# A change to a kernel

A Trainium2 kernel in raw Bass. Each change is traced through the code before it is run; then its result is given, and at the end why.

## The inputs

From the reference program:

~~~python
kernel_name = 'mk_decoder_postln_d1_seqx_r8_4095b5'
~~~

The reference program's inputs, by name, type and shape:

~~~text
x: float32 [64, 128, 128]
ctx_1024: float32 [64, 120, 128]
L0_attn_Wq: float32 [128, 128]
L0_attn_bq: float32 [128]
L0_attn_Wk: float32 [128, 128]
L0_attn_bk: float32 [128]
L0_attn_Wv: float32 [128, 128]
L0_attn_bv: float32 [128]
L0_attn_Wo: float32 [128, 128]
L0_attn_bo: float32 [128]
L0_xattn_ln_m_g: float32 [128]
L0_xattn_ln_m_b: float32 [128]
L0_xattn_ln_l_g: float32 [128]
L0_xattn_ln_l_b: float32 [128]
L0_xattn_Wq: float32 [128, 1024]
L0_xattn_Wkv: float32 [128, 2048]
L0_xattn_Wout: float32 [1024, 128]
L0_ffn_gate_w: float32 [8, 128]
L0_ffn_w_gate: float32 [8, 128, 176]
L0_ffn_w_up: float32 [8, 128, 176]
L0_ffn_w_down: float32 [8, 176, 128]
L0_ffn_sw_gate: float32 [128, 352]
L0_ffn_sw_up: float32 [128, 352]
L0_ffn_sw_down: float32 [352, 128]
~~~

## The kernel

This version passes the check below. Parts that the changes do not touch are left out, as marked.

~~~python
from contextlib import ExitStack
import concourse.bass as bass
from concourse import mybir
F32 = mybir.dt.float32
F32R = mybir.dt.float32r
ALU = mybir.AluOpType
ACT = mybir.ActivationFunctionType
AX = mybir.AxisListType.X
P = 128
EXPERTS = 8
B = 64
S = 128
D = 128
C = 120
H = 16
EPS = 1e-5
def wait(engine, semaphore, count):
    if not isinstance(count, int) or count > 0:
        engine.wait_ge(semaphore, count)
# ... lines 20 to 24 left out
def pipelined(engine, step, count=B, head=4, tail=4):
# ... lines 26 to 31 left out
class Room:
    def __init__(self, nc, stack, tag):
        self.nc, self.stack, self.tag = nc, stack, tag
    def sbuf(self, name, shape, dtype=F32):
        return self.stack.enter_context(self.nc.sbuf_tensor(f"{self.tag}_{name}", shape, dtype))
    def psum(self, name, shape):
        return self.stack.enter_context(self.nc.psum_tensor(f"{self.tag}_{name}", shape, F32))
    def sem(self, name):
        return self.stack.enter_context(self.nc.semaphore(f"{self.tag}_{name}"))
def constants(nc, ident, tri):
    with ExitStack() as stack:
        room = Room(nc, stack, "const")
# ... lines 44 to 55 left out
class LaterWeights:
    def __init__(self, nc, stack, gains, w_q, w_kv, w_out, gate_w, w_gate, w_up, w_down, sw_gate, sw_up, sw_down):
        room = Room(nc, stack, "w")
        I = w_q.shape[1]
# ... lines 60 to 66 left out
        self.gain = room.sbuf("gain", [P, 4])
# ... lines 68 to 76 left out
    def load(self, sp):
# ... lines 78 to 81 left out
        for n, g in enumerate(gains):
            sp.dma_start(self.gain[:, n:n + 1], g.rearrange("(d o) -> d o", o=1)).then_inc(self.gains_loaded, 16)
        sp.dma_start(self.gw_rows[:], gate_w).then_inc(self.gains_loaded, 16)
        for n, (w, sw) in enumerate(((w_gate, sw_gate), (w_up, sw_up))):
# ... lines 86 to 97 left out
BATCHES = len(PER)
# ... lines 99 to 105 left out
FIRST_ROW = [sum(BATCH_ROWS[:n]) for n in range(BATCHES + 1)]
PER_CLOSE = EXPERTS + max(SPARE)
WIDTH = D + 4
GROUP = 4
# ... lines 110 to 119 left out
def batch_of(pair):
    return max(n for n in range(BATCHES) if pair * 2 >= FIRST[n])
class Slots:
    def __init__(self, nc, stack, later):
        room = Room(nc, stack, "slots")
# ... lines 125 to 158 left out
        self.mom = room.sbuf("mom", [P, 2, 2])
# ... lines 160 to 165 left out
        self.before = room.sbuf("before", [P, P], F32R)
        self.ones = room.sbuf("ones", [P, P], F32R)
# ... lines 168 to 182 left out
        self.xT_psum, self.xT_ready = room.sem("xT_psum"), room.sem("xT_ready")
# ... lines 184 to 186 left out
        self.mom_ready, self.vare_ready, self.rstd_ready = room.sem("mom_ready"), room.sem("vare_ready"), room.sem("rstd_ready")
    def deviation(self, pool, n):
        pool.wait_ge(self.mom_ready, n * 2 + 2)
        self.nc.gpsimd.tensor_scalar(self.vare[:], self.mom[:, :, 1], EPS, None, ALU.add).then_inc(self.vare_ready, 1)
        pool.wait_ge(self.vare_ready, n + 1)
        self.nc.gpsimd.tensor_tensor(self.rstd[:], self.vare[:], self.half[:, 0:2], ALU.pow).then_inc(self.rstd_ready, 1)
    def normalise(self, pool, n, u):
        pool.wait_ge(self.rstd_ready, n + 1)
        wait(pool, self.scattered[n % 2], n // 2 * 64)
        self.nc.gpsimd.tensor_scalar(self.staged[:, n % 2, 0, u, 0:D], self.hsum[:, u, :], self.mom[:, u, 0:1],
                                     self.rstd[:, u:u + 1], ALU.subtract, ALU.mult).then_inc(self.staged_ready, 1)
    def keep(self, pool, X, n):
        pool.wait_ge(self.staged_ready, n * 2 + 2)
        self.nc.gpsimd.tensor_copy(X[:, n * 2 * D:(n + 1) * 2 * D].rearrange("p (u d) -> p u d", u=2),
# ... lines 201 to 206 left out
    def scatter(self, pool, n, c, u):
        pool.wait_ge(self.twin_ready, n * 2 + 2)
        pool.wait_ge(self.routed, (n + 1) * STEPS)
        self.nc.gpsimd.indirect_dma_start(self.rows, bass.IndirectOffsetOnAxis(self.slot[:, n % 2, c, u:u + 1], 0),
# ... lines 211 to 220 left out
    def turned_rows(self, act, bank, n):
        act.wait_ge(self.xT_psum, n + 1)
# ... lines 223 to 228 left out
    def turn_rows(self, pe, bank, ident, n):
# ... lines 230 to 232 left out
        last.then_inc(self.xT_psum, 1)
# ... lines 234 to 239 left out
    def ranks(self, pe, bank, n):
        pe.wait_ge(self.routed, n * STEPS + RANK_STEP - 1)
        at = 3 * S
        self.nc.tensor.matmul(bank[:, at:at + 3 * EXPERTS], self.ones[:], self.picked[:, 0:3].rearrange("p k e -> p (k e)"),
# ... lines 244 to 246 left out
    def route(self, dve, bank, n, first_k, end_k):
        v = self.nc.vector
        par = n % 2
        base = self.base[:, batch_of(n)]
        top, z, at, two, den, inv_den, second = (self.col[:, k, :] for k in range(7))
        indices = self.index[:].unsqueeze(1).broadcast_to([P, 2, EXPERTS])
# ... lines 253 to 255 left out
        def across(column):
            return column.unsqueeze(2).broadcast_to([P, 2, EXPERTS])
# ... lines 258 to 260 left out
        for k in range(first_k, end_k):
# ... lines 262 to 270 left out
            elif k == 1:
                done = v.tensor_tensor(shifted[:], logit, across(top), ALU.subtract)
# ... lines 273 to 278 left out
            elif k == 3:
                done = v.tensor_reduce(z, score[:], AX, ALU.add)
            elif k == 4:
                done = v.tensor_tensor(equal[:], score[:], across(top), ALU.is_equal)
            elif k in (5, 11):
                done = v.scalar_tensor_tensor(order[:], equal[:], TOP, indices, ALU.mult, ALU.add)
# ... lines 285 to 288 left out
            elif k == 8:
                done = v.scalar_tensor_tensor(rest[:], chosen[:, 0], -4.0, score[:], ALU.mult, ALU.add)
# ... lines 291 to 294 left out
            elif k == 14:
                done = v.tensor_tensor(picked[:, 1:4:2], chosen[:, 0], chosen[:, 1], ALU.add)
            elif k == 15:
                done = v.tensor_tensor(picked[:, 2], picked[:, 1].bitcast(F32), picked[:, 3].bitcast(F32), ALU.add)
            elif k == 16:
                done = v.tensor_tensor(two, top, second, ALU.add)
            elif k == 17:
                done = v.tensor_tensor(place[:], rank, base.unsqueeze(1).broadcast_to([P, 2, EXPERTS]),
                                       ALU.add)
            elif k == 18:
                done = v.tensor_tensor(base, base, grown, ALU.add)
            elif k == 19:
                done = v.tensor_tensor(taken[:], chosen[:], place[:].unsqueeze(1).broadcast_to([P, 2, 2, EXPERTS]),
                                       ALU.mult)
            elif k == 20:
                done = v.tensor_reduce(goes[:], taken[:], AX, ALU.add)
# ... lines 311 to 313 left out
            elif k == 22:
                done = v.scalar_tensor_tensor(den, z, 1e-20, two, ALU.mult, ALU.add)
            elif k == 23:
                done = v.reciprocal(inv_den, den)
            else:
                if k == 24:
                    dve.wait_ge(self.staged_ready, n * 2 + 2)
                done = v.scalar_tensor_tensor(staged[:, par, k - 24, :, D + 1], (top, second)[k - 24], ROUTE_SCALE,
                                              inv_den, ALU.mult, ALU.mult)
            done.then_inc(routed, 1)
    def table(self, dve, n, k):
        v = self.nc.vector
        blocks, per, after = BLOCKS[n], PER[n], n * TABLE
# ... lines 327 to 336 left out
        elif k == 2:
            done = v.tensor_scalar(count, base, 1.0 / P, -FIRST_ROW[n] / P, ALU.mult, ALU.add)
        elif k == 3:
            done = v.scalar_tensor_tensor(count, number[:, 0:EXPERTS], -REGION[n] / P, count, ALU.mult, ALU.add)
        elif k == 4:
            done = v.tensor_tensor(over, count.unsqueeze(2).broadcast_to([1, EXPERTS, per]),
                                   number[:, 0:per].unsqueeze(1).broadcast_to([1, EXPERTS, per]), ALU.is_gt)
        elif k == 5:
            done = v.tensor_reduce(needed, over, AX, ALU.add)
        elif k == 6:
            done = v.tensor_tensor(self.upto, number[:, 0:EXPERTS].unsqueeze(2).broadcast_to([1, EXPERTS, EXPERTS]),
                                   number[:, 0:EXPERTS].unsqueeze(1).broadcast_to([1, EXPERTS, EXPERTS]), ALU.is_ge)
        elif k == 7:
            done = v.tensor_tensor(self.summed, needed.unsqueeze(1).broadcast_to([1, EXPERTS, EXPERTS]), self.upto, ALU.mult)
        elif k == 8:
            done = v.tensor_reduce(until, self.summed, AX, ALU.add)
        elif k == 9:
            done = v.tensor_scalar(skip, needed, float(-P), float(REGION[n]), ALU.mult, ALU.add)
        elif k == 10:
            done = v.tensor_tensor(passed, number[:, 0:blocks].unsqueeze(2).broadcast_to([1, blocks, EXPERTS]),
                                   until.unsqueeze(1).broadcast_to([1, blocks, EXPERTS]), ALU.is_ge)
        elif k == 11:
            done = v.tensor_reduce(found[:, 0], passed, AX, ALU.add)
        elif k == 12:
            done = v.tensor_tensor(passed, passed, skip.unsqueeze(1).broadcast_to([1, blocks, EXPERTS]), ALU.mult)
        elif k == 13:
            done = v.tensor_reduce(found[:, 1], passed, AX, ALU.add)
        elif k == 14:
            done = v.tensor_scalar(found[:, 0], found[:, 0], float(EXPERTS - 1), None, ALU.min)
        elif k == 15:
            done = v.tensor_copy(self.expert_of[:, where], found[:, 0])
        elif k == 16:
            done = v.scalar_tensor_tensor(found[:, 1], number[:, 0:blocks], float(P), found[:, 1], ALU.mult, ALU.add)
        elif k == 17:
            done = v.tensor_scalar(found[:, 1], found[:, 1], float(FIRST_ROW[n]), None, ALU.add)
        else:
            done = v.tensor_copy(self.row_of[:, where], found[:, 1])
        done.then_inc(self.table_ready, 1)
    def close_regions(self, sp, rows, n):
        at = FIRST_ROW[n] + EXPERTS * REGION[n]
        sp.dma_start(self.rows[at:at + SPARE[n] * P, :].rearrange("(k p) w -> p k w", p=P),
                     rows[:, EXPERTS:EXPERTS + SPARE[n], :]).then_inc(self.tails_stored[n], 16)
        for e in range(EXPERTS):
            end = sp.value_load(self.end_of[0:1, n, e:e + 1], min_val=0, max_val=FIRST_ROW[BATCHES] - P)
            sp.dma_start(self.rows[bass.ds(end, P), :], rows[:, e, :]).then_inc(self.tails_stored[n], 16)
    def load_rows(self, sp, q):
        for i in range(q * SET, min((q + 1) * SET, TOTAL)):
            row = sp.value_load(self.row_of[0:1, i:i + 1], min_val=0, max_val=FIRST_ROW[BATCHES] - P)
            sp.dma_start(self.x_rows[:, i % RING, :], self.rows[bass.ds(row, P), :]).then_inc(self.rows_loaded[q % LOADS], 16)
    def load_all(self, sp, g):
        for n in range(2):
            sp.dma_start(self.all_xT[:, g % 2, n * 2 * S:(n + 1) * 2 * S], self.turned[g * 2 + n]
                         ).then_inc(self.all_loaded[g % 2], 16)
    def store_turned(self, sp, n):
        sp.wait_ge(self.xT_ready, n + 1)
        sp.dma_start(self.turned[n], self.xT[:, n % 2, :]).then_inc(self.turned_stored[n % 2], 16)
def linear_attention(nc, X, lat, ident, tri, x, weights, biases, later):
    E = D // H
    NE = E + 1
    QK = 2 * D
    PAIRS = B // 2
    CHUNKS = (0, 1, 4, 8, 16, 24)
    LOW = 32
    ROWS = 64
    with ExitStack() as stack:
        room = Room(nc, stack, "lin")
        w_rows = room.sbuf("w_rows", [P, 4, D])
        w = room.sbuf("w", [P, 4 * D])
        b_qk = room.sbuf("b_qk", [ROWS, 2, QK])
        b_qk_parts = room.sbuf("b_qk_parts", [ROWS, 2, QK], F32R)
        b_v = room.sbuf("b_v", [D, 1])
# ... lines 408 to 413 stand in the diff
        mag = room.sbuf("mag", [P, 2 * QK])
        dec = room.sbuf("dec", [P, 2 * QK])
        log = room.sbuf("log", [P, 2 * QK])
        qk = room.sbuf("qk", [P, 2, 2, QK])
        kv = room.sbuf("kv", [P, 2, E, H, E])
        prod = room.sbuf("prod", [P, 2, NE, H, E])
        numden = room.sbuf("numden", [P, 2, 2, NE, H])
        inv = room.sbuf("inv", [P, 2, 2, H])
        att = room.sbuf("att", [P, 2, H, E])
# ... lines 423 to 428 stand in the diff
        half = room.sbuf("half", [P, 4])
        nlat = room.sbuf("nlat", [P, 2, 2, D])
        ps_t = room.psum("ps_t", [P, 512])
        ps_qk = room.psum("ps_qk", [P, 512])
        ps_vy = room.psum("ps_vy", [P, 512])
        ps_cum = room.psum("ps_cum", [P, 2, 1024])
        ps_den = room.psum("ps_den", [P, 512])
        w_loaded, bqk_loaded, bvo_loaded = room.sem("w_loaded"), room.sem("bqk_loaded"), room.sem("bvo_loaded")
        x_loaded = [room.sem(f"x_loaded{n}") for n in range(len(CHUNKS))]
        lat_stored = [room.sem(f"lat_stored{n}") for n in range(2)]
        wT_psum, wT_ready = room.sem("wT_psum"), room.sem("wT_ready")
        set_ready = room.sem("set_ready")
        b_hi_ready, b_lo_ready = room.sem("b_hi_ready"), room.sem("b_lo_ready")
        xT_psum, xT_ready = room.sem("xT_psum"), room.sem("xT_ready")
        aT_psum, aT_ready = room.sem("aT_psum"), room.sem("aT_ready")
        qk_psum, vy_psum = room.sem("qk_psum"), room.sem("vy_psum")
        pos_ready, v_ready = room.sem("pos_ready"), room.sem("v_ready")
        wide_ready, bias_psum, bias_ready = room.sem("wide_ready"), room.sem("bias_psum"), room.sem("bias_ready")
        mag_ready, dec_ready, log_ready = room.sem("mag_ready"), room.sem("dec_ready"), room.sem("log_ready")
        qk_ready, kv_ready = room.sem("qk_ready"), room.sem("kv_ready")
# ... lines 449 to 455 stand in the diff
        block = stack.enter_context(nc.Block())
        def here(s):
            return there(s, PAIRS)
        def rows_of(dram, s, rows):
            return dram[bass.ds(s * 2, 2), rows, :].rearrange("b s d -> s b d")
        @block.sync
        def _(sp):
            def load_chunk(n):
                first, end = CHUNKS[n] * 2, (CHUNKS + (PAIRS,))[n + 1] * 2
                sp.dma_start(X[:, first * D:end * D].rearrange("s (b d) -> s b d", d=D),
                             x[first:end].rearrange("b s d -> s b d")).then_inc(x_loaded[n], 16)
            for n, weight in enumerate(weights):
                sp.dma_start(w_rows[:, n, :], weight).then_inc(w_loaded, 16)
            for n in range(len(CHUNKS)):
                load_chunk(n)
            def step(t, par):
                s5 = t - 5
                if here(s5):
                    sp.wait_ge(nlat_ready, s5 * 2 + 2)
                    sp.dma_start(rows_of(lat, s5, slice(0, S)), nlat[:, 1 - par]).then_inc(lat_stored[1 - par], 16)
                if isinstance(t, int) and t == 5:
                    later.load(sp)
            pipelined(sp, step, PAIRS, 6, 6)
            for par in range(2):
                sp.wait_ge(lat_stored[par], 16 * PAIRS // 2)
        @block.gpsimd
        def _(pool):
# ... lines 483 to 502 stand in the diff
                        wait(pool, cum_psum, s1 * 2 - 1 + u)
                        k_u = qk[:, 1 - par, u, D:QK].rearrange("p (h d) -> p h d", h=H)
                        v_u = v[:, 1 - par, u].rearrange("p (h e) -> p e h", h=H)
                        nc.gpsimd.tensor_tensor(kv[:, u], k_u.unsqueeze(1).broadcast_to([P, E, H, E]),
                                                v_u.unsqueeze(3).broadcast_to([P, E, H, E]), ALU.mult
                                                ).then_inc(kv_ready, 1)
                if here(s2):
                    pool.wait_ge(inv_ready, s2 + 1)
                    wait(pool, aT_psum, s2)
                    nc.gpsimd.tensor_tensor(att[:].rearrange("p u h e -> p u e h"), numden[:, par, :, 0:E, :],
                                            inv[:, par].unsqueeze(2).broadcast_to([P, 2, E, H]), ALU.mult
                                            ).then_inc(att_ready, 1)
            pipelined(pool, step, PAIRS, 6, 4)
        @block.scalar
        def _(act):
            act.wait_ge(set_ready, 1)
            for row in (0, LOW):
                for n in range(2):
                    act.dma_start(b_qk[row:row + 1, :, n * D:(n + 1) * D],
                                  biases[n].rearrange("(o u d) -> o u d", o=1, u=1).broadcast_to([1, 2, D])
                                  ).then_inc(bqk_loaded, 16)
            act.dma_start(b_v[:], biases[2].rearrange("(d o) -> d o", o=1)).then_inc(bvo_loaded, 16)
            act.dma_start(b_o[:], biases[3].rearrange("(o d) -> o d", o=1).broadcast_to([P, D])).then_inc(bvo_loaded, 16)
            nc.scalar.preload_act_table_set("natural_log_exp_and_others")
            act.wait_ge(wT_psum, 1)
            nc.scalar.copy(w[:], ps_t[:]).then_inc(wT_ready, 1)
            def step(t, par):
                s3, s4 = t - 3, t - 4
                if here(t):
                    act.wait_ge(xT_psum, t + 1)
                    nc.scalar.copy(turned[:, 0:2, :], ps_t[:, 0:2 * S]).then_inc(xT_ready, 1)
                def normalise(out, rows, column, ready):
# ... lines 535 to 540 stand in the diff
                        normalise(nlat[:, par, u, :], res[:, par, u, :], 2 + u, nlat_ready)
                    for u in range(2):
                        normalise(X[:, bass.ds((s4 * 2 + u) * D, D)], res[:, par, u, :], u, x1_ready)
                if here(s3):
                    act.wait_ge(aT_psum, s3 + 1)
                    nc.scalar.copy(turned[:, 2:4, :], ps_t[:, 2 * S:4 * S]).then_inc(aT_ready, 1)
                if here(t):
                    act.wait_ge(qk_psum, t + 1)
                    wait(act, dec_ready, t)
                    nc.scalar.activation(mag[:], ps_qk[:], ACT.Abs).then_inc(mag_ready, 1)
                    act.wait_ge(mag_ready, t + 1)
                    wait(act, log_ready, t)
                    nc.scalar.activation(dec[:], mag[:], ACT.Exp, scale=-1.0).then_inc(dec_ready, 1)
                    wait(act, qk_ready, t - 1)
                    nc.scalar.activation(pos[:, par], ps_qk[:], ACT.Relu).then_inc(pos_ready, 1)
                    act.wait_ge(dec_ready, t + 1)
                    wait(act, qk_ready, t)
                    nc.scalar.activation(log[:], dec[:], ACT.Ln, bias=1.0).then_inc(log_ready, 1)
                    act.wait_ge(vy_psum, t + 1)
                    wait(act, sum_ready, s3 + 1)
                    wait(act, kv_ready, t * 2 - 2)
                    nc.scalar.copy(v[:, par].rearrange("p u d -> p (u d)"), ps_vy[:, 0:2 * D]).then_inc(v_ready, 1)
            pipelined(act, step, PAIRS, 4, 4)
        @block.vector
        def _(dve):
            dve.wait_ge(bqk_loaded, 64)
            nc.vector.tensor_copy(b_qk_parts[:], b_qk[:]).then_inc(b_hi_ready, 1)
            dve.wait_ge(b_hi_ready, 1)
            low = slice(LOW, LOW + 1)
            nc.vector.tensor_tensor(b_qk_parts[low], b_qk[low], b_qk_parts[low].bitcast(F32), ALU.subtract
                                    ).then_inc(b_lo_ready, 1)
            dve.wait_ge(bvo_loaded, 32)
# ... lines 573 to 578 stand in the diff
                q = qk[:, par, u, 0:D].rearrange("p (o f) -> p o f", o=1).broadcast_to([P, E, D])
                nc.vector.tensor_tensor(prod[:, u, 0:E].rearrange("p e h d -> p e (h d)"),
# ... lines 581 to 587 stand in the diff
                    dve.wait_ge(log_ready, s1 + 1)
# ... lines 589 to 601 stand in the diff
                                            ps_den[:, 0:2 * D].rearrange("p (u f) -> p u f", u=2), qk[:, par, :, 0:D],
                                            ALU.mult).then_inc(den_taken, 1)
                    dve.wait_ge(den_taken, s2 + 1)
                    wait(dve, att_ready, s2 - 1)
# ... lines 606 to 612 stand in the diff
                                            ).then_inc(sum_ready, 1)
                if here(s2):
                    dve.wait_ge(numden_ready, s2 + 1)
                    nc.vector.reciprocal(inv[:, par], numden[:, par, :, E, :]).then_inc(inv_ready, 1)
                if here(s3):
                    wait_apart(dve, b_lo_ready, (sum_ready, s3 + 1), (mom_ready, s3 * 2))
# ... lines 619 to 633 stand in the diff
            pe.wait_ge(w_loaded, 64)
            for n in range(4):
                last = nc.tensor.transpose(ps_t[:, n * D:(n + 1) * D], w_rows[:, n, :], ident[:])
            last.then_inc(wT_psum, 1)
            pe.wait_ge(wT_ready, 1)
            pe.wait_ge(b_lo_ready, 1)
            pe.wait_ge(wide_ready, 1)
            nc.tensor.matmul(ps_den[:, 0:D], b_v_wide[:], w[:, 3 * D:4 * D], start=True, stop=True).then_inc(bias_psum, 1)
            pe.wait_ge(set_ready, 3)
            def turn_rows(t):
                wait(pe, aT_ready, t - 3)
                if t in CHUNKS:
                    pe.wait_ge(x_loaded[CHUNKS.index(t)], 16)
                for u in range(2):
                    last = nc.tensor.transpose(ps_t[:, u * S:(u + 1) * S], X[:, (t * 2 + u) * D:(t * 2 + u + 1) * D],
                                               ident[:])
                last.then_inc(xT_psum, 1)
            turn_rows(0)
            def step(t, par):
                s1, s3 = t - 1, t - 3
                if here(t):
                    pe.wait_ge(xT_ready, t + 1)
                    wait(pe, pos_ready, t)
                    nc.tensor.matmul(ps_qk[:], ones[:], b_qk_parts[:].rearrange("p u f -> p (u f)"), start=True, stop=False)
                    for u in range(2):
                        last = nc.tensor.matmul(ps_qk[:, u * QK:(u + 1) * QK], turned[:, u, :], w[:, 0:QK], start=False,
                                                stop=(u == 1))
                    last.then_inc(qk_psum, 1)
                if here(s3):
                    pe.wait_ge(att_ready, s3 + 1)
                    wait(pe, aT_ready, s3)
                    for u in range(2):
                        last = nc.tensor.transpose(ps_t[:, (2 + u) * S:(3 + u) * S],
                                                   att[:, u].rearrange("p h e -> p (h e)"), ident[:])
                    last.then_inc(aT_psum, 1)
                if here(t):
                    wait(pe, v_ready, t)
                if here(s3 - 1):
                    pe.wait_ge(sum_ready, s3)
                if here(t):
                    for u in range(2):
# ... lines 675 to 684 stand in the diff
                    turn_rows(t + 1)
                if here(s1):
                    pe.wait_ge(qk_ready, s1 + 1)
                    if s1 == 0:
                        pe.wait_ge(bias_ready, 1)
                    wait(pe, den_taken, s1)
                    nc.tensor.matmul(ps_den[:, 0:2 * D], tri[:], qk[:, 1 - par, :, D:QK], start=True, stop=True
                                     ).then_inc(den_psum, 1)
                    for u in range(2):
                        pe.wait_ge(kv_ready, s1 * 2 + u + 1)
                        wait(pe, cum_taken, s1 * 2 - 1 + u)
                        flat = kv[:, u].rearrange("p e h d -> p (e h d)")
                        for n in range(2):
                            last = nc.tensor.matmul(ps_cum[:, u, n * 512:(n + 1) * 512], tri[:],
                                                    flat[:, n * 512:(n + 1) * 512], start=True, stop=True)
                        last.then_inc(cum_psum, 1)
            pipelined(pe, step, PAIRS, 4, 4)
def split_product(nc, out, stationary, moving, first=True, last=True):
    nc.tensor.matmul(out, stationary[0], moving[1], start=first, stop=False)
    nc.tensor.matmul(out, stationary[1], moving[0], start=False, stop=False)
    return nc.tensor.matmul(out, stationary[0], moving[0], start=False, stop=last)
def cross_attention(nc, X, lat, ctx, ident, tri, later, slots):
    DH = 64
    I = H * DH
    K = C + S
    KT = K // 2
    PAIRS = H // 2
    UNITS = 2 * PAIRS
    ROUNDS = B // 2
    RINGS = 4
    BANKS = 3
    LEAD = 3
    GANG = 4
    GANGS = UNITS // GANG
    SETS = 6 + (BATCHES + 1) * EXPERTS
    MADE = FIRST[1] // 2 + 2
    U32 = mybir.dt.uint32
    with ExitStack() as stack:
        room = Room(nc, stack, "x")
        wq, wkv, wo, gain = later.wq, later.wkv, later.wo, later.gain
        M_part = [room.sbuf(f"M_{n}", [P, H, D], F32R) for n in ("hi", "lo")]
        wv_part = [room.sbuf(f"wv_{n}", [P, I], F32R) for n in ("hi", "lo")]
        nk = room.sbuf("nk", [KT, 2, 2, 2, D])
        kT_full = room.sbuf("kT_full", [P, 2, K])
        kT_part = [room.sbuf(f"kT_{n}", [P, 2, 2, K], F32R) for n in ("hi", "lo")]
        G_part = [room.sbuf(f"G_{n}", [P, 2, 2, 2, S], F32R) for n in ("hi", "lo")]
        V = room.sbuf("V", [KT, 2, 2, 2, I // 2])
# ... lines 732 to 740 left out
        hsum, mom, half, gwT, ids, index = slots.hsum, slots.mom, slots.half, slots.gwT, slots.ids, slots.index
        before, ones, picked = slots.before, slots.ones, slots.picked
# ... lines 743 to 751 left out
        set_ready = room.sem("set_ready")
        staged_ready, routed, mom_ready = slots.staged_ready, slots.routed, slots.mom_ready
# ... lines 754 to 769 left out
        sum_ready, stat_ready = room.sem("sum_ready"), room.sem("stat_ready")
# ... lines 771 to 777 left out
        def _(sp):
            def load(b, par):
                pair = bass.ds(b, 2)
                sp.dma_start(nk[0:C, par, :, 0, :], ctx[pair].rearrange("b s d -> s b d")).then_inc(ctx_loaded[par], 16)
                sp.dma_start(nk[C:KT, par, :, 0, :], lat[pair, 0:KT - C, :].rearrange("b s d -> s b d")
                             ).then_inc(lat_loaded[par], 16)
                sp.dma_start(nk[:, par, :, 1, :], lat[pair, KT - C:S, :].rearrange("b s d -> s b d")
# ... lines 785 to 814 left out
        def _(pool):
            nc.gpsimd.memset(half[:], -0.5).then_inc(set_ready, 1)
            pool.wait_ge(set_ready, 1)
            def keys_hi(n, par):
                wait_apart(pool, set_ready, (kT_ready, n + 1))
                nc.gpsimd.tensor_copy(kT_part[0][:, par], kT_full[:]).then_inc(kT_hi_ready, 1)
            def keys_lo(n, par):
                pool.wait_ge(kT_hi_ready, n + 1)
                nc.gpsimd.tensor_tensor(kT_part[1][:, par], kT_full[:], kT_part[0][:, par].bitcast(F32), ALU.subtract
                                        ).then_inc(kT_lo_ready, 1)
            def context_deviation(n):
                wait_apart(pool, set_ready, (cmom_ready, n * 2 + 2))
                nc.gpsimd.tensor_scalar(cvare[:], cmom[:, :, 1], EPS, None, ALU.add).then_inc(cvare_ready, 1)
                pool.wait_ge(cvare_ready, n + 1)
                nc.gpsimd.tensor_tensor(crstd[:], cvare[:], half[0:C, 0:2], ALU.pow).then_inc(crstd_ready, 1)
            def normalise_context(n, par, u):
                wait_apart(pool, set_ready, (crstd_ready, n + 1))
                rows = nk[0:C, par, u, 0, :]
                nc.gpsimd.tensor_scalar(rows, rows, cmom[:, u, 0:1], crstd[:, u:u + 1], ALU.subtract, ALU.mult
                                        ).then_inc(ctx_ready, 1)
            def split_weights(n, k):
# ... lines 836 to 842 left out
                elif k == 4:
                    nc.gpsimd.tensor_tensor(later.shared[n][1][:], later.rows[:, n, later.FE:later.FA],
                                            later.shared[n][0][:].bitcast(F32), ALU.subtract).then_inc(part_ready, 1)
                else:
                    e = slice((k - 2) * half_e, (k - 1) * half_e)
                    pool.wait_ge(part_ready, n * 5 + 2)
                    nc.gpsimd.tensor_tensor(later.gate_up[1][:, e, n, :], raw[:, e, :],
                                            later.gate_up[0][:, e, n, :].bitcast(F32), ALU.subtract).then_inc(part_ready, 1)
            def weights(n, k):
                pool.wait_ge(inv_ready, n + 1)
                nc.gpsimd.tensor_tensor(prob[:, k], prob[:, k], inv[:, k].unsqueeze(2).broadcast_to([P, 2, K]), ALU.mult
                                        ).then_inc(prob_ready, 1)
            def body(r, par):
                unit = r * UNITS
                for s in range(UNITS):
# ... lines 858 to 870 left out
                    if s == 9 and r:
                        slots.keep(pool, X, r - 1)
# ... lines 873 to 882 left out
            nc.gpsimd.iota(ids[:], [[B * S, 2], [S, B]], base=0, channel_multiplier=1).then_inc(set_ready, 1)
            nc.gpsimd.iota(slots.number_i[:], [[1, max(BLOCKS)]], base=0, channel_multiplier=0).then_inc(set_ready, 1)
            nc.gpsimd.memset(ones[:].bitcast(F32), 1.0).then_inc(set_ready, 1)
            nc.gpsimd.memset(picked[:].bitcast(F32), 0.0).then_inc(set_ready, 1)
            for e in range(EXPERTS):
                nc.gpsimd.memset(index[:, e:e + 1], float(e)).then_inc(set_ready, 1)
                for n in range(BATCHES):
                    nc.gpsimd.memset(slots.base[:, n, e:e + 1], float(FIRST_ROW[n] + e * REGION[n])).then_inc(set_ready, 1)
            nc.gpsimd.tensor_tensor(before[:], tri[:], ident[:], ALU.subtract).then_inc(set_ready, 1)
# ... lines 892 to 906 left out
        def _(act):
# ... lines 908 to 917 left out
            def G_hi(n, pair):
                act.wait_ge(G_psum, n + 1)
                nc.scalar.copy(G_part[0][:, pair], ps_G[:]).then_inc(G_hi_ready, 1)
            def exponentials(n, k):
                act.wait_ge(max_ready, n + 1)
                for h in range(2):
                    nc.scalar.activation(prob[:, k, h, :], ps_S[:, n % BANKS, h * K:(h + 1) * K], ACT.Exp,
                                         bias=nmax[:, k, h:h + 1], accum_out=total[:, k, h:h + 1]).then_inc(exp_ready, 1)
# ... lines 926 to 948 left out
        def _(dve):
            dve.wait_ge(later.gains_loaded, 80)
            def keys(n):
# ... lines 952 to 954 left out
                nc.vector.tensor_scalar(kT_full[:, :, 0:C], rows[:, :, 0:C], gain[:, 0:1], gain[:, 1:2], ALU.mult, ALU.add)
                nc.vector.tensor_scalar(kT_full[:, :, C:K], rows[:, :, C:K], gain[:, 2:3], gain[:, 3:4], ALU.mult, ALU.add
# ... lines 957 to 964 left out
            def G_lo(n, pair):
                dve.wait_ge(G_hi_ready, n + 1)
                nc.vector.tensor_tensor(G_part[1][:, pair].rearrange("p h u q -> p (h u q)"), ps_G[:],
                                        G_part[0][:, pair].bitcast(F32).rearrange("p h u q -> p (h u q)"), ALU.subtract
# ... lines 969 to 982 left out
            def residual(r):
                dve.wait_ge(y_psum, r + 1)
                wait(dve, staged_ready, r * 2)
                nc.vector.tensor_tensor(hsum[:].rearrange("p u d -> p (u d)"), ps_V[:, 0:2 * D],
                                        X[:, bass.ds(r * 2 * D, 2 * D)], ALU.add).then_inc(sum_ready, 1)
                dve.wait_ge(sum_ready, r + 1)
                for u in range(2):
                    nc.vector.bn_stats(stat[:, u, :], hsum[:, u, :]).then_inc(stat_ready, 1)
                for u in range(2):
                    wait_apart(dve, later.gains_loaded, (stat_ready, r * 2 + u + 1))
                    nc.vector.bn_aggr(mom[:, u, :], stat[:, u, :]).then_inc(mom_ready, 1)
# ... lines 994 to 1023 left out
            def M_lo(n):
                dve.wait_ge(M_hi_ready, n + 1)
                heads = slice(n // 2 * 8 + n % 2, n // 2 * 8 + n % 2 + 7, 2)
                nc.vector.scalar_tensor_tensor(M_part[1][:, heads, :], ps_T[:, n % 2, :].rearrange("p (h d) -> p h d", h=4),
                                               DH ** -0.5, M_part[0][:, heads, :].bitcast(F32), ALU.mult, ALU.subtract
# ... lines 1029 to 1031 left out
            nc.vector.tensor_tensor(wv_part[1][:], wkv[:, I:2 * I], wv_part[0][:].bitcast(F32), ALU.subtract
# ... lines 1033 to 1053 left out
        def _(pe):
# ... lines 1055 to 1088 left out
            pe.wait_ge(set_ready, SETS)
            def make_G(pair, keys_par, j):
# ... lines 1091 to 1097 left out
            def scores(k, u, keys_par, pair):
                for h in range(2):
                    last = split_product(nc, ps_S[:, k, h * K:(h + 1) * K], [g[:, pair, h, u, :] for g in G_part],
# ... lines 1101 to 1126 left out
            def body(r, par):
                unit = r * UNITS
                for s in range(UNITS):
# ... lines 1130 to 1160 left out
                    if u:
                        if s == 3 and later_round(r):
                            pe.wait_ge(sum_ready, r)
# ... lines 1164 to 1197 left out
def experts(nc, X, ident, later, slots, out):
# ... lines 1199 to 1203 left out
    DEEP = 4
# ... lines 1205 to 1218 left out
    with ExitStack() as stack:
        room = Room(nc, stack, "e")
# ... lines 1221 to 1232 left out
        mom = room.sbuf("mom", [P, DEEP, GROUP, 2])
        vare = room.sbuf("vare", [P, DEEP, GROUP])
        rstd = room.sbuf("rstd", [P, DEEP, GROUP])
        shift = room.sbuf("shift", [P, DEEP, GROUP])
# ... lines 1237 to 1256 left out
        pair_ready, sum_ready = room.sem("pair_ready"), room.sem("sum_ready")
        stat_ready, mom_ready = room.sem("stat_ready"), room.sem("mom_ready")
        vare_ready, rstd_ready = room.sem("vare_ready"), room.sem("rstd_ready")
        shift_ready, result_ready = room.sem("shift_ready"), room.sem("result_ready")
# ... lines 1261 to 1267 left out
        def load_back(engine, g, c):
            wait(engine, sum_ready, g - BACKS + 1)
# ... lines 1270 to 1284 left out
        def back_at(t, *delays):
            for g, start in enumerate(BACK_TIME):
# ... lines 1287 to 1336 left out
        def _(pool):
# ... lines 1338 to 1340 left out
            slots.keep(pool, X, LAST)
# ... lines 1342 to 1346 left out
            def scatter(i):
                pool.wait_ge(y_ready, i + 1)
                nc.gpsimd.indirect_dma_start(slots.results,
                                             bass.IndirectOffsetOnAxis(x_rows[:, i % RING, D:D + 1].bitcast(mybir.dt.uint32), 0),
                                             y[:, i % (SET * SENDS), :], None).then_inc(sent[i // SET % SENDS], 16)
            def add_pair(g):
                pool.wait_ge(back_loaded[g % BACKS], (g // BACKS + 1) * 32)
                nc.gpsimd.tensor_tensor(back[:, g % BACKS, 0], back[:, g % BACKS, 0], back[:, g % BACKS, 1], ALU.add
                                        ).then_inc(pair_ready, 1)
            def root(g):
                wait(pool, shift_ready, g - DEEP + 1)
# ... lines 1358 to 1373 left out
        def _(act):
# ... lines 1375 to 1396 left out
            def normalise(g, pair):
                if pair == 0:
                    act.wait_ge(shift_ready, g + 1)
                    wait(act, stored[g % DEEP], g // DEEP * 16)
                for k in (pair * 2, pair * 2 + 1):
                    nc.scalar.activation(result[:, g % DEEP, k, :], hsum[:, g % DEEP, k, :], ACT.Identity,
                                         bias=shift[:, g % DEEP, k:k + 1], scale=rstd[:, g % DEEP, k:k + 1]
                                         ).then_inc(result_ready, 1)
            for t in range(STEPS_ALL):
# ... lines 1406 to 1421 left out
                for pair in range(2):
                    g = back_at(t, 6 + pair, 5 + pair)
                    if g is not None:
                        normalise(g, pair)
# ... lines 1426 to 1431 left out
        def _(dve):
            v = nc.vector
            def lo(i):
                dve.wait_ge(hi_ready, i + 1)
                v.tensor_tensor(xT_part[1][:, i % 2, :], ps_x[:, 0:P],
                                xT_part[0][:, i % 2, :].bitcast(F32), ALU.subtract).then_inc(lo_ready, 1)
            def product(i):
                dve.wait_ge(silu_ready, i + 1)
                wait(dve, h_psum, i - 1)
                v.scalar_tensor_tensor(hidden[:, i % 2, :], silu[:, i % 2, :], x_rows[:, i % RING, D + 1:D + 2],
                                       ps_gu[:, i % 2, F:2 * F], ALU.mult, ALU.mult).then_inc(hidden_ready, 1)
# ... lines 1443 to 1448 left out
            def all_lo(g):
                dve.wait_ge(all_hi_ready, g + 1)
                v.tensor_tensor(all_part[1][:, g % 2, :], all_xT[:, g % 2, :], all_part[0][:, g % 2, :].bitcast(F32),
                                ALU.subtract).then_inc(all_lo_ready, 1)
            def all_product(g, k):
# ... lines 1454 to 1458 left out
                v.tensor_tensor(all_hidden[0:rows, g % 2, k, :], all_silu[0:rows, n % 2, :], ps_up[0:rows, :], ALU.mult
                                ).then_inc(all_hidden_ready, 1)
            def add_shared(g):
                dve.wait_ge(s_psum, g + 1)
                dve.wait_ge(slots.X_ready, (g + 1) * GROUP // 2)
                rows = X[:, g * TOKENS:(g + 1) * TOKENS]
                v.tensor_tensor(rows, rows, ps_s[:], ALU.add).then_inc(added, 1)
            def add_back(g):
# ... lines 1467 to 1469 left out
                v.tensor_tensor(hsum[:, g % DEEP].rearrange("p n d -> p (n d)"), back[:, g % BACKS, 0].rearrange("p n d -> p (n d)"),
                                X[:, g * TOKENS:(g + 1) * TOKENS], ALU.add).then_inc(sum_ready, 1)
                dve.wait_ge(sum_ready, g + 1)
                for k in range(2):
                    v.bn_stats(stat[:, k, :], hsum[:, g % DEEP, k, :]).then_inc(stat_ready, 1)
            def moments(g):
# ... lines 1476 to 1478 left out
                for k in range(GROUP):
                    v.bn_aggr(mom[:, g % DEEP, k, :], stat[:, k, :]).then_inc(mom_ready, 1)
                dve.wait_ge(mom_ready, (g + 1) * GROUP)
                wait(dve, rstd_ready, g - DEEP + 1)
                v.tensor_scalar(vare[:, g % DEEP], mom[:, g % DEEP, :, 1], EPS, None, ALU.add).then_inc(vare_ready, 1)
            def shifts(g):
                dve.wait_ge(rstd_ready, g + 1)
                v.scalar_tensor_tensor(shift[:, g % DEEP, :], mom[:, g % DEEP, :, 0], -1.0, rstd[:, g % DEEP, :], ALU.mult, ALU.mult
                                       ).then_inc(shift_ready, 1)
# ... lines 1488 to 1517 left out
        def _(pe):
# ... lines 1519 to 1522 left out
            def gate_up(i, e):
                pe.wait_ge(lo_ready, i + 1)
                wait(pe, hidden_ready, i - 1)
                split_product(nc, ps_gu[:, i % 2, 0:2 * F], [x[:, i % 2, :] for x in xT_part],
                              [w[:, bass.ds(e, 1), :, :].rearrange("p o n f -> p (o n f)") for w in later.gate_up]
# ... lines 1528 to 1535 left out
            def project_down(i, e):
                pe.wait_ge(hT_ready, i + 1)
                wait(pe, y_ready, i)
                for n in range(2):
                    last = nc.tensor.matmul(ps_y[:, 0:D], hT[:, i % 2, n * P:(n + 1) * P],
                                            later.down[:, bass.ds(e, 1), n, :].rearrange("p o d -> p (o d)"),
# ... lines 1542 to 1595 left out
def decoder(nc, x, ctx, Wq, bq, Wk, bk, Wv, bv, Wo, bo, m_g, m_b, l_g, l_b, xWq, xWkv, xWout,
            gate_w, w_gate, w_up, w_down, sw_gate, sw_up, sw_down, out):
    lat = nc.dram_tensor("latents", (B, S, D), F32, kind="Internal").ap()
    with ExitStack() as stack:
        X = stack.enter_context(nc.sbuf_tensor("X", [P, B * D], F32))
# ... lines 1601 to 1605 left out
        linear_attention(nc, X, lat, ident, tri, x, (Wq, Wk, Wv, Wo), (bq, bk, bv, bo), later)
        slots = Slots(nc, stack, later)
        cross_attention(nc, X, lat, ctx, ident, tri, later, slots)
        experts(nc, X, ident, later, slots, out)
# ... lines 1610 to 1627 left out
~~~

## The check

Each version is built for the chip and then run in the instruction-level simulator with its race detector on. The run must end, and the outputs must be finite and agree with the reference within bounds. A version can fail by a data race, a semaphore race, a deadlock, NaN or inf, wrong values, a read of memory that it has not written, or a refusal by the build. The simulator fills memory that was never written with NaN and refuses most reads of bytes that still belong to an earlier tile.

## Change 1, to the kernel above

~~~diff
--- before.py
+++ after.py
@@ -408,6 +408,7 @@
         b_v_wide = room.sbuf("b_v_wide", [D, P])
         ones = room.sbuf("ones", [ROWS, P], F32R)
         b_o = room.sbuf("b_o", [P, D])
+        b_o_parts = room.sbuf("b_o_parts", [ROWS, 2, D], F32R)
         turned = room.sbuf("turned", [P, 4, S])
         pos = room.sbuf("pos", [P, 2, 2 * QK])
         v = room.sbuf("v", [P, 2, 2, D])
@@ -423,6 +424,8 @@
         res = room.sbuf("res", [P, 2, 2, D])
         stat = room.sbuf("stat", [P, 2, 6])
         mom = room.sbuf("mom", [P, 2, 2, 2])
+        minus = room.sbuf("minus", [P, 2, 2])
+        least = room.sbuf("least", [P, 2])
         square = room.sbuf("square", [P, 2, 4])
         scale = room.sbuf("scale", [P, 2, 4])
         shift = room.sbuf("shift", [P, 2, 4])
@@ -449,7 +452,7 @@
         den_psum, cum_psum = room.sem("den_psum"), room.sem("cum_psum")
         den_taken, cum_taken = room.sem("den_taken"), room.sem("cum_taken")
         numden_ready, inv_ready, att_ready = room.sem("numden_ready"), room.sem("inv_ready"), room.sem("att_ready")
-        bias_added, sum_ready = room.sem("bias_added"), room.sem("sum_ready")
+        sum_ready, bias_split, bias_parts = room.sem("sum_ready"), room.sem("bias_split"), room.sem("bias_parts")
         stat_ready, mom_ready = room.sem("stat_ready"), room.sem("mom_ready")
         square_ready, scale_ready, shift_ready = (room.sem(n) for n in ("square_ready", "scale_ready", "shift_ready"))
         x1_ready, nlat_ready = room.sem("x1_ready"), room.sem("nlat_ready")
@@ -483,20 +486,23 @@
             nc.gpsimd.memset(b_qk[:], 0.0).then_inc(set_ready, 1)
             nc.gpsimd.memset(half[:], -0.5).then_inc(set_ready, 1)
             nc.gpsimd.memset(ones[:].bitcast(F32), 1.0).then_inc(set_ready, 1)
-            pool.wait_ge(set_ready, 3)
-            pool.wait_ge(bias_ready, 1)
+            nc.gpsimd.memset(b_o_parts[:].bitcast(F32), 0.0).then_inc(set_ready, 1)
+            nc.gpsimd.memset(least[:, 0:1], EPS).then_inc(set_ready, 1)
+            nc.gpsimd.memset(least[:, 1:2], EPS * EPS).then_inc(set_ready, 1)
+            pool.wait_ge(set_ready, 6)
             def step(t, par):
                 s1, s2, s4 = t - 1, t - 2, t - 4
                 if here(s4):
-                    pool.wait_ge(square_ready, s4 * 2 + 2)
+                    pool.wait_ge(square_ready, s4 * 3 + 3)
                     wait(pool, x1_ready, s4 * 2 - 2)
                     nc.gpsimd.tensor_tensor(scale[:, par, :], square[:, par, :], half[:], ALU.pow
                                             ).then_inc(scale_ready, 1)
+                    pool.wait_ge(scale_ready, s4 + 1)
+                    nc.gpsimd.tensor_tensor(shift[:, par, :].rearrange("p (k u) -> p k u", k=2),
+                                            scale[:, par, :].rearrange("p (k u) -> p k u", k=2),
+                                            minus[:, par, :].unsqueeze(1).broadcast_to([P, 2, 2]), ALU.mult
+                                            ).then_inc(shift_ready, 1)
                 if here(s1):
-                    pool.wait_ge(xT_psum, s1 + 1)
-                    pair = X[:, bass.ds(s1 * 2 * D, 2 * D)]
-                    nc.gpsimd.tensor_tensor(pair.rearrange("p (b d) -> p b d", b=2), pair.rearrange("p (b d) -> p b d", b=2),
-                                            b_o[:].unsqueeze(1).broadcast_to([P, 2, D]), ALU.add).then_inc(bias_added, 1)
                     pool.wait_ge(v_ready, s1 + 1)
                     pool.wait_ge(qk_ready, s1 + 1)
                     for u in range(2):
@@ -535,6 +541,14 @@
                     nc.scalar.activation(out, rows, ACT.Identity, bias=shift[:, par, column:column + 1],
                                          scale=scale[:, par, column:column + 1]).then_inc(ready, 1)
                 if here(s4):
+                    if s4 == 0:
+                        act.wait_ge(set_ready, 6)
+                    act.wait_ge(mom_ready, s4 * 2 + 2)
+                    for n, gain in enumerate((1.0, 1.0 + EPS)):
+                        nc.scalar.activation(square[:, par, n * 2:n * 2 + 2], mom[:, par, :, 1], ACT.Identity,
+                                             bias=least[:, n:n + 1], scale=gain).then_inc(square_ready, 1)
+                    nc.scalar.activation(minus[:, par, :], mom[:, par, :, 0], ACT.Identity, scale=-1.0
+                                         ).then_inc(square_ready, 1)
                     act.wait_ge(shift_ready, s4 + 1)
                     wait(act, lat_stored[par], landed(s4, par) - 16)
                     for u in range(2):
@@ -573,6 +587,14 @@
             nc.vector.tensor_copy(b_v_wide[:], b_v[:].broadcast_to([D, P])).then_inc(wide_ready, 1)
             dve.wait_ge(bias_psum, 1)
             nc.vector.tensor_tensor(b_o[:], b_o[:], ps_den[:, 0:D], ALU.add).then_inc(bias_ready, 1)
+            dve.wait_ge(bias_ready, 1)
+            dve.wait_ge(set_ready, 4)
+            for row in (0, LOW):
+                nc.vector.tensor_copy(b_o_parts[row:row + 1], b_o[row:row + 1].unsqueeze(1).broadcast_to([1, 2, D])
+                                      ).then_inc(bias_split, 1)
+            dve.wait_ge(bias_split, 2)
+            nc.vector.tensor_tensor(b_o_parts[low], b_o[low].unsqueeze(1).broadcast_to([1, 2, D]), b_o_parts[low].bitcast(F32),
+                                    ALU.subtract).then_inc(bias_parts, 1)
             def numerators(s, par, u):
                 wait(dve, numden_ready, s)
                 dve.wait_ge(cum_psum, s * 2 + u + 1)
@@ -581,7 +603,7 @@
                                         ps_cum[:, u, :].rearrange("p (e f) -> p e f", e=E), q, ALU.mult
                                         ).then_inc(cum_taken, 1)
             def step(t, par):
-                s1, s2, s3, s4 = t - 1, t - 2, t - 3, t - 4
+                s1, s2, s3 = t - 1, t - 2, t - 3
                 if here(s2):
                     numerators(s2, par, 0)
                 if here(s1):
@@ -589,13 +611,6 @@
                     wait(dve, den_psum, s1 - 1)
                     nc.vector.tensor_tensor(qk[:, 1 - par].rearrange("p u f -> p (u f)"), pos[:, 1 - par], log[:], ALU.add
                                             ).then_inc(qk_ready, 1)
-                if here(s4):
-                    dve.wait_ge(scale_ready, s4 + 1)
-                    wait(dve, x1_ready, s4 * 2 - 2)
-                    nc.vector.scalar_tensor_tensor(shift[:, par, :].rearrange("p (k u) -> p k u", k=2),
-                                                   mom[:, par, :, 0].unsqueeze(1).broadcast_to([P, 2, 2]), -1.0,
-                                                   scale[:, par, :].rearrange("p (k u) -> p k u", k=2), ALU.mult,
-                                                   ALU.mult).then_inc(shift_ready, 1)
                 if here(s2):
                     numerators(s2, par, 1)
                     nc.vector.tensor_tensor(prod[:, :, E].rearrange("p u h d -> p u (h d)"),
@@ -606,7 +621,6 @@
                     nc.vector.tensor_reduce(numden[:, par], prod[:], AX, ALU.add).then_inc(numden_ready, 1)
                 if here(s3):
                     dve.wait_ge(vy_psum, t + 1)
-                    dve.wait_ge(bias_added, s3 + 1)
                     wait(dve, x1_ready, (s3 - 1) * 2)
                     nc.vector.tensor_tensor(res[:, 1 - par], ps_vy[:, 2 * D:4 * D].rearrange("p (u f) -> p u f", u=2),
                                             X[:, bass.ds(s3 * 2 * D, 2 * D)].rearrange("p (u f) -> p u f", u=2), ALU.add
@@ -619,15 +633,10 @@
                     for u in range(2):
                         nc.vector.bn_stats(stat[:, u, :], res[:, 1 - par, u, :]).then_inc(stat_ready, 1)
                 if here(s3):
+                    wait(dve, square_ready, (s3 - 1) * 3)
                     for u in range(2):
                         wait_apart(dve, b_lo_ready, (stat_ready, s3 * 2 + u + 1))
                         nc.vector.bn_aggr(mom[:, 1 - par, u, :], stat[:, u, :]).then_inc(mom_ready, 1)
-                if here(s3):
-                    dve.wait_ge(mom_ready, s3 * 2 + 2)
-                    nc.vector.tensor_scalar(square[:, 1 - par, 0:2], mom[:, 1 - par, :, 1], EPS, None, ALU.add
-                                            ).then_inc(square_ready, 1)
-                    nc.vector.tensor_scalar(square[:, 1 - par, 2:4], mom[:, 1 - par, :, 1], 1.0 + EPS, EPS * EPS,
-                                            ALU.mult, ALU.add).then_inc(square_ready, 1)
             pipelined(dve, step, PAIRS, 6, 4)
         @block.tensor
         def _(pe):
@@ -675,10 +684,14 @@
                         last = nc.tensor.matmul(ps_vy[:, u * D:(u + 1) * D], turned[:, u, :], w[:, QK:3 * D],
                                                 start=True, stop=True)
                 if here(s3):
+                    if s3 == 0:
+                        pe.wait_ge(bias_parts, 1)
+                    nc.tensor.matmul(ps_vy[:, 2 * D:4 * D], ones[:], b_o_parts[:].rearrange("p u f -> p (u f)"),
+                                     start=True, stop=False)
                     pe.wait_ge(aT_ready, s3 + 1)
                     for u in range(2):
                         last = nc.tensor.matmul(ps_vy[:, (2 + u) * D:(3 + u) * D], turned[:, 2 + u, :], w[:, 3 * D:4 * D],
-                                                start=True, stop=True)
+                                                start=False, stop=(u == 1))
                 if here(t) or here(s3):
                     last.then_inc(vy_psum, 1)
                 if here(t + 1):
~~~

### Trace

1. The diff, hunk by hunk.
- New SBUF `b_o_parts` [64, 2, D] F32R.
- New SBUF `minus` [P,2,2] and `least` [P,2].
- Semaphore `bias_added` goes; `bias_split` and `bias_parts` come.
- Pool: three more memsets raise `set_ready` to 6, `square_ready` counts 3 per pair, `shift` is now made here, and the in-place addition of `b_o` to `X` goes.
- Scalar: makes `square` and `minus` from `mom`.
- Vector: splits `b_o` into `b_o_parts`; loses the shift, the square and the wait on `bias_added`; gains a wait on `square_ready`.
- Tensor: a bias matmul opens `ps_vy[:, 2D:4D]` before the wait on `aT_ready`; the two output matmuls now accumulate.

2. Bias split. `b_o` is broadcast over all partitions, and `ps_den[:, 0:D]` is added, raising `bias_ready`. Vector waits for `bias_ready` 1 and `set_ready` 4, the fourth memset being `b_o_parts`. It copies rows 0 and 32, waits for `bias_split` 2, then rewrites row 32 as `b_o - hi`. Other rows are zero. With 64 rows of ones, each output is hi + lo. Both inputs of the subtraction start at partition 32, so they share a quadrant. PE waits for `bias_parts` 1 at `s3 == 0`, and for `set_ready` 3, which covers `ones`. Values and first reads are good.

3. Is the accumulation right? `start=True` clears the bits of the whole 2 KiB bank in the quadrants written, as the Trainium skill's PSUM page says. In the same bank sit the v columns 0:256, already finished with `start=True, stop=True` and never accumulated further. The bias matmul sets the bits on columns 256:512, and both output matmuls add onto them. Arithmetic is right, and `ps_vy` + `X` now gives the sum that used to come from the biased `X`.

4. The removed Pool addition took along a wait on `xT_psum` and one on `bias_ready`. `X` is now read by PE transposes and by Vector, then overwritten by Scalar at `s4`. Vector's read follows `vy_psum` t+1, itself after the transposes of that pair; Scalar's overwrite follows `mom_ready`, which follows the sum. `ps_den` is protected from the first den matmul by PE's own `bias_ready` wait at `s1 == 0`.

5. Statistics. At t=4 (s4=0, par=0), Scalar waits for `set_ready` 6 and `mom_ready` 2, and writes `square[:,0,0:2]` = var + EPS, `square[:,0,2:4]` = (1+EPS)·var + EPS², and `minus[:,0]` = -mean. That is three increments, and Pool waits for `s4*3+3` = 3. Pool raises to -0.5, waits for `scale_ready` 1, multiplies by `minus` and raises `shift_ready` to 1. The old formulas are the same. Scalar then waits for `shift_ready` 1. `least` [P,1] operands are written before 6.

6. Could `mom`, `minus` or `shift` be overwritten early? At s3=2 Vector writes `mom` slot 0 after `square_ready` 3, so pair 0 is read. At s4=2 Scalar rewrites `square` and `minus` slot 0; it already passed `shift_ready` 2 in its preceding step, beyond Pool's reads of pair 0. Pool's write of `scale` and `shift` for s4=2 follows `x1_ready` 2, i.e. pair 0's normalisation into `X`, the last in Scalar's order for that pair. Last trip s4=31: Pool waits for 96 = 32·3. No cycle appears: Scalar's squares depend on Vector's previous step, Pool's scale on Scalar, and Scalar's normalise on Pool.

7. Who else uses the `ps_vy` bank when the bias matmul starts? Scalar reads `ps_vy[:, 0:2 * D]` for v, and Vector reads `ps_vy[:, 2 * D:4 * D]` for the sum. Middle trip t=10: PE does `wait(pe, v_ready, t)` = 10, covering Scalar's copy of pair 9, and `pe.wait_ge(sum_ready, s3)` = 7, covering Vector's read for s3=6. Both precede the bias matmul. Ordered.

8. Tail, t=32, s3=29. `if here(t): wait(pe, v_ready, t)` is skipped because here(32) is false. Scalar's last copy (t=31, raising `v_ready` to 32) reads columns 0:256 of this bank. Before the change the first write at t=32 came after `pe.wait_ge(aT_ready, s3 + 1)` = 30. Scalar raises that in its step 32, after the v copy of step 31 in its strict FIFO. Now the bias matmul stands in front of that wait.

9. Does another wait imply `v_ready` 32 by then? PE's waits before the bias matmul:
- `att_ready` 30: Pool step 31, after `inv_ready` 30 and `kv_ready` work that needed `v_ready` 31 only (s1=30).
- `aT_ready` 29: Scalar step 31, issued before that step's v copy.
- `sum_ready` 29: Vector step 31 (s3=28), which needs `vy_psum` 32, PE's own increment, and `x1_ready` 54.
- PE step 31, s1=30: `qk_ready` 31 (needs `log_ready` 31), `den_taken` 30, `kv_ready` 62 (needs `v_ready` 31) and `cum_taken` values from s ≤ 30.
- `inv_ready` 30: Vector step 31, needing `numden_ready` 30, and nothing from the v copy of t=31.
- The new `square_ready` 84 reached through Pool step 31 is raised at the head of Scalar's step 31, again before its v copy.
None reaches `v_ready` 32. That is first required by Pool at s1=31, in Pool step 32, after the `att` that PE waited for.

10. Do disjoint columns excuse it? The same PSUM page says two engines in one bank and quadrant collide even at disjoint columns, and that reads against a TensorE write raise `PSUM_COLLISION`. The kernel treats this bank that way: Scalar's v copy does `wait(act, sum_ready, s3 + 1)`, keeping off Vector's read of other columns. That copy at t=31 is gated on `sum_ready` 29, a value that PE's bias matmul at t=32 also waits for, so neither follows the other. Pool's `att` product usually delays PE, which may hide the overlap in time but does not order it.

11. Later tail steps t=33 and t=34: PE passed `aT_ready` 30 in step 32, which comes after Scalar's last v copy, and `sum_ready` 30 and 31 cover Vector. Only t=32 is exposed.

12. Weighing: values, counts and first reads hold, and no deadlock or semaphore fault was found. The one fault is the t=32 bias matmul writing the `ps_vy` bank while Scalar's v copy of pair 31 may still read it, ordered by nothing. A race detector going by semaphore order is expected to report it; one that flags only overlap in time, or only shared bytes, could let it through. Forecast: a data race in the form of a PSUM bank conflict.

Verdict before the run: it fails with a data race (chance of passing: 23 in 100).

### Result

The version failed with a data race.

~~~text
PsumBankConflict: PSUM bank conflict (core 0): PE WRITE(lin_ps_vy) and the earlier Activation READ(lin_ps_vy) both use PSUM bank 2, partitions 0-31, and nothing orders them: the earlier instruction is Activation instruction #424 and engine PE is only synchronized with Activation instructions through #419.
Prior Instruction I-1501 : ACT TensorCopy wait:S[lin_kv_ready]>=60 out=[dt.float32@lin_v_set+256:[[512, 128], [1, 256]]] in=[dt.float32@lin_ps_vy_set:[[512, 128], [1, 256]]]  update:S[lin_v_ready]++1
Current Instruction I-3481 :  PE Matmult wait:S[lin_sum_ready]>=29 out=[dt.float32@lin_ps_vy_set+256:[[512, 128], [1, 256]]] in=[dt.float32r@lin_b_o_parts_set:[[256, 64], [1, 256]], dt.float32r@lin_ones_set:[[128, 64], [1, 128]]] start_tensor_calc=True stop_tensor_calc=False tile_size=(64, 128) tile_position=(0, 0) 
~~~

## Trying a fix

Steps 8 to 10 found this fault. PE's WRITE(lin_ps_vy) is the bias matmul at t=32, carrying `sum_ready` 29; the Activation READ, #424, is the v copy of t=31, waiting for `kv_ready` 60. PE is synchronized only through #419. It needs `v_ready` 32 first.

~~~diff
--- before.py
+++ after.py
@@ -676,5 +676,5 @@
                                                    att[:, u].rearrange("p h e -> p (h e)"), ident[:])
                     last.then_inc(aT_psum, 1)
-                if here(t):
+                if here(t - 1):
                     wait(pe, v_ready, t)
                 if here(s3 - 1):
~~~

At t=32 `here(t - 1)` holds, so PE waits for `v_ready` 32, raised by the last v copy, before the bias matmul. At t=0 the old wait was empty anyway. That copy needs `vy_psum` 32, `sum_ready` 29 and `kv_ready` 60, none of which depends on PE's step 32, so no cycle arises. Steps 33 and 34 come after the wait. The remaining risk is a second fault hidden behind the first, or an unexpected bound in `there`, which is likely a range test. Chance of passing: 88 in 100.

The patched version passed the check.

The pass confirms that the missing order was PE's wait for `v_ready` 32 at t=32, and shows no second fault; the patched version was not run on a chip. The patch cures the fault and keeps the whole change. That `there` is a range test was a guess at left-out lines. Another mend, not run, would be to put the bias matmul after `pe.wait_ge(aT_ready, s3 + 1)`, the wait that gave the order before the change.

## Why change 1 failed

The rule is in the Trainium skill's PSUM page: accesses by two engines to one bank and quadrant must be ordered, even at disjoint columns. Before the change, the first write to this bank at t=32 followed `aT_ready` 30, which Scalar raises in step 32, after its last v copy. On a chip an overlap would raise `PSUM_COLLISION` and could corrupt v. How often the two would overlap was not measured.

The trace in hindsight. Steps 8 to 10 decided it: the skipped `v_ready` wait at t=32, the list of PE's other waits, and the bank rule. That list leaves out a few waits, such as `xT_ready` 32, which Scalar also raises before its v copy of step 31, so the conclusion stands.

The result settles step 12's doubt: the checker goes by ordering and by bank, so disjoint columns and Pool's delay excuse nothing.

The bodies of `there` and `pipelined` are left out. The use of t=32 rested on the names and on the tail argument, and both the message and the pass of the patched version agree with it. Step 12 named no second fault, and the run showed none.

To carry over. When a write to a shared PSUM bank is moved ahead of an existing wait in a software pipeline, list what that wait ordered. Recheck the tail steps, where waits guarded by `here(t)` drop out while later stages still run.
